# A change to a kernel

A Trainium2 kernel in raw Bass. Each change is traced through the code before it is run; then its result is given, and at the end why.

## The kernel

This version passes the check below. Parts that the changes do not touch are left out, as marked.

~~~python
from contextlib import ExitStack
import concourse.bass as bass
from concourse import mybir
ALU = mybir.AluOpType
ACT = mybir.ActivationFunctionType
AX = mybir.AxisListType
F32 = mybir.dt.float32
BF16 = mybir.dt.bfloat16
U8 = mybir.dt.uint8
P = 128
GB = 4
T = GB * P
EPS = 1e-5
NEG = -1.0e30
TAPS = 4
NS = 16
NH, DH = 16, 64
EA, KA = 8, 2
ED, KD = 15, 3
DTR = 8
LEAK = 0.01
CLAMP = 30.0
WORK = 5
SENT = -1.0
def head_at(pos):
    quad, j = divmod(pos, 4)
    return 8 * (quad // 2) + 2 * j + quad % 2
class Steps:
    def __init__(self, sem, names):
        self.sem, self.names, self.no, self.next = sem, names, {n: i for i, n in enumerate(names)}, 0
        assert len(self.no) == len(names)
    def done(self, name):
        assert self.names[self.next] == name, (self.names[self.next], name)
        self.next = (self.next + 1) % len(self.names)
        return self.sem, 1
    def at(self, name, g=0):
        return self.sem, g * len(self.names) + self.no[name] + 1
class WorkBanks:
    def __init__(self, uses, before=()):
        n = len(uses)
        assert len(set(uses)) == n and n >= WORK
        self.last = uses[-WORK:]
        self.bank = {u: (i - n) % WORK for i, u in enumerate(uses)}
        self.prev = {}
        holder = {i: (u, True) for i, u in enumerate(before)}
        for u in uses:
            self.prev[u] = holder.get(self.bank[u])
            holder[self.bank[u]] = (u, False)
SHIFT = {"mix": 3, "pre": 2, "scan": 2, "att": 1, "ffn": 0}
# ... lines 50 to 75 left out
      for item in [("scan", f"h{s}"), *a, ("scan", f"d{s}"), *b, ("scan", f"r{s}"), *c]],
# ... lines 77 to 113 left out
DVE_STEPS = {
    "mix": {"lgA": ["lg"], "router": router_steps(KA), **{f"m{k}": [f"lk{k}", f"gu{k}", f"h{k}"] for k in range(4)}, "m4": ["lk4", "h4"],
            "norm": NORM_V},
    "pre": {"bc": ["bc_r", "bc_lo"], "d": ["cl0", "cl1"], "sp": ["de0", "de1", "du"]},
    "scan": {"start": ["drive0"], **{f"h{s}": [f"state{s}"] for s in range(NS)},
             **{f"d{s}": [f"drive{s + 1}"] for s in range(NS - 1)}, **{f"r{s}": [f"read{s}"] for s in range(NS)}},
# ... lines 120 to 122 left out
    "ffn": {"norm": NORM_V, "lgD": ["lg"], "router": router_steps(KD), **{f"e{e}": [f"c{e}"] for e in range(ED)}, "fin": ["out"]},
}
POOL_STEPS = {
    "pre": {"xy": ["xy"]},
# ... lines 127 to 133 stand in the diff
    return [step for st, item in SCHEDULE if st == stage for step in table[stage].get(item, [])]
def body_uses(stages):
    return [(st, u) for st, item in SCHEDULE if st in stages and st != "scan"
            for u in PE_STEPS[st].get(item, []) if not u.startswith("acc")]
def mixture_block_kernel(nc, A, out):
    x, cond_64, fside, mask = A["x"], A["cond_64"], A["fside_16xSxS_0"], A["mask_BxS_bk0"]
    NB = x.shape[0]
    NG = NB // GB
    assert x.shape[1] == P and x.shape[2] == P and NB % GB == 0
    with ExitStack() as ctx:
        def sb(name, shape, dt=F32):
            return ctx.enter_context(nc.sbuf_tensor(name, shape, dt))
        def sem(name):
            return ctx.enter_context(nc.semaphore(name))
        work = [ctx.enter_context(nc.psum_tensor(f"work{i}", [P, 512], F32)) for i in range(WORK)]
# ... lines 149 to 151 left out
        ident = sb("ident", [P, P])
        ident_bf = sb("ident_bf", [P, P], BF16)
        ones_row = sb("ones_row", [1, P])
        ones_bf = sb("ones_bf", [P, P], BF16)
        eps_col = sb("eps_col", [P, 1])
        sel_bc = sb("sel_bc", [96, 32], BF16)
        sel_a = sb("sel_a", [3 * EA, EA, 64], BF16)
        sel_d = sb("sel_d", [P, ED], BF16)
        w_gate = sb("w_gate", [P, EA, 64])
        w_up = sb("w_up", [P, EA, 64])
        w_down = sb("w_down", [P, 4, P])
        sw_gate = sb("sw_gate", [P, P])
        sw_up = sb("sw_up", [P, P])
        sw_down = sb("sw_down", [P, P])
        wt_n = sb("wt_n", [EA, P])
        wg_n = sb("wg_n", [EA, 64])
        cond_n = sb("cond_n", [NB, 64])
        wt_t = sb("wt_t", [P, EA])
        wg_t = sb("wg_t", [64, EA])
        cond_t = sb("cond_t", [64, NB])
        cond_logits = sb("cond_logits", [P, NB, EA])
        conv_w = sb("conv_w", [P, 2, TAPS])
        conv_t = sb("conv_t", [P, TAPS, 2, P])
        res_t = sb("res_t", [P, 2, P])
        out_t = sb("out_t", [P, 2, P])
        xp_t = sb("xp_t", [P, 2, 104])
        dtw_t = sb("dtw_t", [104, 2, P])
        a_neg = sb("a_neg", [P, 2, NS])
        cols = sb("cols", [P, 12])
        conv_b, dt_b, d_skip = cols[:, 0:2], cols[:, 2:4], cols[:, 4:6]
        ln_g, ln_b, g_in, g_out, sb1, sb2 = (cols[:, i:i + 1] for i in range(6, 12))
        w_q = sb("w_q", [P, NH * DH])
        w_k2 = sb("w_k2", [P, 2, DH])
        w_vn = sb("w_vn", [P, DH + NH])
        null_sum = sb("null_sum", [P, NH])
        null_v = sb("null_v", [P, 1])
        vn_row = sb("vn_row", [1, DH + NH])
        w_o = sb("w_o", [P, 8, P])
        o_row = sb("o_row", [1, P])
        bias = sb("bias", [P, NH, P])
        mask_u8 = sb("mask_u8", [P, T], U8)
        r_w = sb("r_w", [P, ED])
        r_b = sb("r_b", [1, ED])
        f_w1 = sb("f_w1", [P, ED, P])
        f_w2 = sb("f_w2", [P, ED, P])
        fs_w1 = sb("fs_w1", [P, P])
        fs_w2 = sb("fs_w2", [P, P])
        f_b1 = sb("f_b1", [P, ED])
        eb2_p = sb("eb2_p", [3 * ED, 3, P], BF16)
        x_n = sb("x_n", [P, GB, P])
        x_t = sb("x_t", [P, T])
        stats = {st: sb(f"stats_{st}", [P, GB, 6]) for st in ("mix", "att", "ffn")}
        mv = {st: sb(f"mv_{st}", [P, GB, 2]) for st in ("mix", "att", "ffn")}
        rstd = {st: sb(f"rstd_{st}", [P, GB]) for st in ("mix", "att", "ffn")}
        xn_n = {st: sb(f"xn_n_{st}", [P, GB, P]) for st in ("mix", "att", "ffn")}
# ... lines 207 to 212 left out
        pr = {"mix": sb("pr_mix", [P, GB, 16]), "ffn": sb("pr_ffn", [P, GB, 24])}
# ... lines 214 to 217 left out
        cw3 = {st: sb(f"cw3_{st}", [P, GB, P], BF16) for st in both}
        cw3_t = {"mix": sb("cw3_t_mix", [3 * EA, T], BF16), "ffn": sb("cw3_t_ffn", [3 * ED, T], BF16)}
# ... lines 220 to 223 left out
        xn_t = sb("xn_t", [P, GB, TAPS - 1 + P])
# ... lines 225 to 231 left out
        decay = sb("decay", [P, 2, 2 * T])
        chain = sb("chain", [P, 3, 2 * T])
# ... lines 234 to 239 left out
        v_a = sb("v_a", [P, GB, DH + 1])
        s_null = sb("s_null", [P, GB, NH])
        key_mask = sb("key_mask", [P, T], BF16)
        sc = sb("sc", [P, 2, NH, P])
# ... lines 244 to 246 left out
        den = sb("den", [P, NH])
        o_n = sb("o_n", [P, NH, DH])
        o_t = sb("o_t", [P, 8, P])
        a_n = sb("a_n", [P, GB, P])
        xf_t = sb("xf_t", [P, T])
        fh = sb("fh", [P, 4, T])
        ff_t = fh[:, 0, :]
# ... lines 254 to 276 stand in the diff
        pe_mix, pe_pre, pe_scan, pe_att, pe_ffn = (pe_s[st] for st in STAGES)
        act_mix, act_pre, act_scan, act_att, act_ffn = (act_s[st] for st in STAGES)
# ... lines 279 to 286 stand in the diff
            **{f"wide{k}": (dve_mix, f"h{k}") for k in range(4)},
            "moe": (act_mix, "y"), "xnT": (act_mix, "xnT"),
            **{u: (act_pre, u) for u in ("u0", "u1", "r0", "r1")},
# ... lines 290 to 293 left out
            **{f"{w}_{b}": (act_att, f"{w}_{b}") for b in range(GB) for w in ("t0", "t1", "t2", "t3", "o0", "o1", "wo")},
            **{f"pv{i}_{b}": (dve_att, f"on{i}_{b}") for b in range(GB) for i in range(3)},
            "xfT": (act_ffn, "xfT"), "lgD": (dve_ffn, "lg"), "cwD": (act_ffn, "cw3"), "z15": (act_ffn, "h15"),
# ... lines 297 to 316 stand in the diff
            for i in range(LOOP[1], NG):
                body(i, banks_of[i], stages_of(i))
        block = ctx.enter_context(nc.Block())
        def row(ap):
            return ap.rearrange("(a n) -> a n", a=1)
        ip = A["L0_attn_in_proj_w"]
# ... lines 323 to 382 stand in the diff
                    if not first(g):
                        sp.wait_ge(*dve_att.at("mask", g - 1))
                    sp.dma_start(mask_u8[:], mask[bass.ds(g * GB, GB), :].rearrange("(o b) s -> o (b s)", o=1)
                                 .to_broadcast([P, T])).then_inc(mask_loaded, 16)
                if "mix" in stages:
                    g = i + SHIFT["mix"]
                    if not first(g):
                        sp.wait_ge(*pool_pre.at("xy", g - 1))
                    sp.dma_start(x_n[:], x[bass.ds(g * GB, GB), :, :].rearrange("b s d -> s b d")
                                 ).then_inc(x_loaded, 16)
                if "ffn" in stages:
                    g = i + SHIFT["ffn"]
# ... lines 395 to 413 stand in the diff
                for stage, item in SCHEDULE:
                    if stage not in stages or item not in POOL_STEPS.get(stage, {}):
                        continue
                    g = i + SHIFT[stage]
                    if item == "xy":
# ... lines 419 to 422 left out
                        pool.tensor_tensor(xy[:], x_n[:], y_n[:], ALU.add).then_inc(*pool_pre.done("xy"))
                    elif stage == "scan":
                        s = int(item[1:])
                        if s == 1:
# ... lines 427 to 429 left out
                            pool.tensor_tensor(y_sum[:], chain[:, 0, :], chain[:, 1, :],
                                               ALU.add).then_inc(*pool_scan.done("y1"))
                        else:
                            pool.wait_ge(*pool_scan.at(f"y{s - 1}", g))
                            pool.wait_ge(*dve_scan.at(f"read{s}", g))
                            pool.tensor_tensor(y_sum[:], y_sum[:], chain[:, s % 3, :],
                                               ALU.add).then_inc(*pool_scan.done(f"y{s}"))
                    else:
                        b = int(item[1:])
                        s = b % 2
                        pool.wait_ge(*dve_att.at(f"mn_{b}", g))
                        pool.tensor_tensor(p_null[:, s, :], s_null[:, b, :], smax[:, s, :],
# ... lines 442 to 478 stand in the diff
                act.activation(rstd[stage][:], mv[stage][:, :, 1], ACT.Ln, bias=eps_col[:]).then_inc(*mine.done("lnv"))
                act.wait_ge(*mine.at("lnv", g))
                act.activation(rstd[stage][:], rstd[stage][:], ACT.Exp, scale=-0.5).then_inc(*mine.done("rstd"))
            def weights_t(stage, use, n, src, g):
                act.wait_ge(*pe_s[stage].at(use, g))
                act.activation(cw3_t[stage][:], src[:].bitcast(BF16)[0:n, 0:T], copy).then_inc(*act_s[stage].done("cw3"))
            def mix(item, g, out_of):
                if item == "xT":
                    act.wait_ge(*pe_mix.at("xT", g))
                    act.activation(x_t[:], out_of("xT")[:], copy).then_inc(*act_mix.done("xT"))
                elif item == "router":
                    act.wait_ge(*dve_mix.at("ls", g))
                    act.activation(pr["mix"][:, :, 0:EA], lg["mix"][:, :, 0:EA], ACT.Exp,
                                   scale=0.5).then_inc(*act_mix.done("exp"))
# ... lines 493 to 513 left out
            def pre(item, g, out_of):
                if item in ("su0", "su1"):
# ... lines 516 to 519 left out
                    act.activation(u_c[:, h, :], out_of(f"u{h}")[:], ACT.Silu,
                                   bias=conv_b[:, h:h + 1]).then_inc(*act_pre.done(f"u{h}"))
# ... lines 522 to 554 left out
            def att(item, g, out_of):
# ... lines 556 to 560 left out
                elif item[0] == "q":
                    k = int(item[1:])
                    act.wait_ge(*pe_att.at(f"q{k}", g))
                    act.activation(q_t[:, k, :], out_of(f"q{k}")[:], copy,
                                   scale=DH ** -0.5).then_inc(*act_att.done(f"q{k}"))
# ... lines 566 to 595 left out
            def ffn(item, g, out_of):
# ... lines 597 to 611 left out
                elif item == "z15":
                    act.wait_ge(*pe_ffn.at("z15", g))
                    act.activation(fh[:, 3, :], out_of("z15")[:], ACT.Relu, bias=sb1).then_inc(*act_ffn.done("h15"))
                elif item in FFN_EXPERTS:
# ... lines 616 to 621 left out
                    act.activation(fh[:, e % 3, :], out_of(f"z{e}")[:], ACT.Relu,
                                   bias=f_b1[:, e:e + 1]).then_inc(*act_ffn.done(f"h{e}"))
                elif item == "fin":
                    act.wait_ge(*pe_ffn.at("acc14", g))
                    act.activation(ff_t, ffn_sum[:], ACT.Identity, bias=sb2).then_inc(*act_ffn.done("ff"))
            todo = {"mix": mix, "pre": pre, "scan": scan, "att": att, "ffn": ffn}
            def body(i, banks, stages):
# ... lines 629 to 669 stand in the diff
                    dve.bn_stats(stats[stage][:, b, :], src[:, b, :]).then_inc(*mine.done(f"st{b}"))
                dve.wait_ge(*mine.at(f"st{GB - 1}", g))
                dve.memset(gap[:, gaps:gaps + 1], 0.0)
                for b in range(GB):
                    dve.bn_aggr(mv[stage][:, b, :], stats[stage][:, b, :]).then_inc(*mine.done(f"mv{b}"))
                dve.wait_ge(*others.at("rstd", g))
                for b in range(GB):
                    dve.tensor_scalar(xn_n[stage][:, b, :], src[:, b, :], mv[stage][:, b, 0:1], rstd[stage][:, b:b + 1],
                                      ALU.subtract, ALU.mult).then_inc(*mine.done(f"xn{b}"))
            def router(stage, g, E, K, gaps):
# ... lines 680 to 684 left out
                dve.tensor_reduce(mx_[:], lg_[:, :, 0:E], AX.X, ALU.max).then_inc(*mine.done("mx"))
# ... lines 686 to 699 left out
                dve.tensor_tensor(cw_[:, :, 0:E], pr_[:, :, 0:E], rest_[:, :, 0:E], ALU.subtract).then_inc(*mine.done("sel"))
# ... lines 701 to 724 left out
                    dve.tensor_tensor(lg["mix"][:, :, 0:EA], out_of("lgA")[:, 0:GB * EA].rearrange("p (b e) -> p b e", b=GB),
                                      cond_logits[:, bass.ds(g * GB, GB), :], ALU.add).then_inc(*dve_mix.done("lg"))
# ... lines 727 to 854 left out
            def ffn(item, g, out_of):
# ... lines 856 to 860 left out
                    dve.tensor_copy(lg["ffn"][:, :, 0:ED],
                                    out_of("lgD")[:, 0:GB * ED].rearrange("p (b e) -> p b e", b=GB)
                                    ).then_inc(*dve_ffn.done("lg"))
                elif item == "router":
                    router("ffn", g, ED, KD, 5)
                elif item in FFN_EXPERTS:
# ... lines 867 to 869 left out
                    dve.tensor_tensor(fh[:, e % 3, :], fh[:, e % 3, :], out_of(f"cw{e}")[:],
                                      ALU.mult).then_inc(*dve_ffn.done(f"c{e}"))
                elif item == "fin":
                    dve.wait_ge(*pe_ffn.at("fin", g))
                    dve.wait_ge(*act_ffn.at("keep", g))
                    dve.tensor_tensor(x2_kept[:], out_of("fin")[:].rearrange("p (b d) -> p b d", b=GB), x2_kept[:],
                                      ALU.add).then_inc(*dve_ffn.done("out"))
            todo = {"mix": mix, "pre": pre, "scan": scan, "att": att, "ffn": ffn}
            def body(i, banks, stages):
# ... lines 879 to 933 stand in the diff
                for b in range(GB):
                    ins = pe.transpose(seq(o, b), src[:, b, :], ident[:])
                return ins
            def parts_to_rows(o, parts):
                for b in range(GB):
                    ins = pe.transpose(o[:].bitcast(BF16)[:, b * P:(b + 1) * P], parts[:, b, :], ident_bf[:])
# ... lines 940 to 942 left out
            def mix(item, g, claim):
                if item == "xT":
                    pe.wait_ge(x_loaded, 16 * (g + 1))
                    to_features(claim("xT"), x_n).then_inc(*pe_mix.done("xT"))
# ... lines 947 to 1100 left out
            def ffn(item, g, claim):
# ... lines 1102 to 1122 left out
                elif item == "acc-1":
# ... lines 1124 to 1129 left out
                    pe.matmul(ffn_sum[:], fs_w2[:], fh[:, 3, :], start=False, stop=False).then_inc(*pe_ffn.done("acc-1"))
                elif item in FFN_EXPERTS:
                    e = int(item[1:])
                    product(claim(f"z{e}"), f_w1[:, e, :], xf_t[:]).then_inc(*pe_ffn.done(f"z{e}"))
# ... lines 1134 to 1137 left out
                elif item == "acc14":
                    accumulate(ED - 1)
                elif item == "fin":
                    o = claim("fin")
                    pe.wait_ge(*act_ffn.at("ff", g))
                    for b in range(GB):
                        ins = pe.transpose(seq(o, b), seq(ff_t, b), ident[:])
# ... lines 1145 to 1159 stand in the diff
    from concourse import mybir as _mybir
    from concourse.bass_utils import run_bass_kernel_spmd as _run
    nc = _bacc.Bacc("TRN2", target_bir_lowering=False, num_devices=1)
    arrays, args = {}, {}
    for name, value in inputs.items():
        a = _np.ascontiguousarray(value)
# ... lines 1166 to 1172 left out
~~~

## The check

Each version is built for the chip and then run in the instruction-level simulator with its race detector on. The run must end, and the outputs must be finite and agree with the reference within bounds. A version can fail by a data race, a semaphore race, a deadlock, NaN or inf, wrong values, a read of memory that it has not written, or a refusal by the build. The simulator fills memory that was never written with NaN and refuses most reads of bytes that still belong to an earlier tile. The race detector takes semaphore waits and drains, with what follows from them, as order. Queue order serves between TensorE's matmuls and transposes, except in the row-tile case below; on another engine it does not order a compute instruction's write after an earlier compute instruction's read, whatever the distance. It also counts as data races, when nothing orders them, two engines on one PSUM bank and 32-partition quadrant, reads included; two matmuls from different row tiles of one tiling mode into one bank and quadrant; and two Pool instructions in which different Q7 cores both read or both write the same 16 partitions, the cores being counted from each operand's start partition. A wait on an engine's compute instruction covers its earlier compute instructions. Most reads of SBUF or PSUM bytes last written under another tensor's name are refused, padding included.

## Change 1, to the kernel above

~~~diff
--- before.py
+++ after.py
@@ -127,7 +127,7 @@
     "scan": {f"r{s}": [f"y{s}"] for s in range(1, NS)},
     "att": {f"S{b}": [f"null_{b}", f"sub_{b}"] for b in range(GB)},
 }
-SETUP_USES = ["s_conv0", "s_conv1", "s_res", "s_out", "s_xp", "s_dt", "s_small", "s_cond", "s_crow"]
+SETUP_USES = {-3: ["s_small", "s_cond"], -2: ["s_conv0", "s_conv1", "s_res", "s_xp", "s_dt"], -1: ["s_out", "s_crow"]}
 def first(g):
     return isinstance(g, int) and g == 0
 def in_order(table, stage):
@@ -254,23 +254,25 @@
         idn = sc[:, 1, 0, :]
         eb2_r, eb_rest = sc[0:3 * ED, 1, 1, :], sc[0:3 * ED, 1, 2, :]
         null_k = sc[:, 1, 3, 0:DH]
+        cond_prod = sc[0:64, 1, 4:6, :].rearrange("p a n -> p (a n)")[:, 0:NB * EA].rearrange("p (b e) -> p b e", b=NB)
+        ones_64 = sc[0:64, 1, 6, :]
+        null_prod = sc[:, 1, 8:16, :].rearrange("p a n -> p (a n)").rearrange("p (h d) -> p h d", h=NH)
         in_n = sc[:, 0, 0:4, :]
         out_n = sc[:, 0, 4:6, :]
         xp_n = sc[0:104, 0, 6:8, :]
         dtw_n = sc[:, 0, 8:10, 0:104]
         conv_sc = chain[:, 0, :].rearrange("p (k h m) -> p k h m", k=TAPS, h=2)
-        null_prod = chain[:, 1, :].rearrange("p (h d) -> p h d", h=NH)
-        loaded = sem("loaded")
+        loaded = [sem(f"loaded{i}") for i in range(3)]
         consts = sem("consts")
         x_loaded = sem("x_loaded")
         mask_loaded = sem("mask_loaded")
         stored = sem("stored")
-        act_set = Steps(sem("act_set"), ["a_exp", "ident_bf", "a_neg", "conv0", "conv1", "res", "out", "xp", "dt",
-                                         "wt", "wg", "cond", "logits", "crow", "eb_hi", "eb_mid"])
-        dve_set = Steps(sem("dve_set"), [f"conv{i}" for i in range(8)]
-                        + ["idn0", "idn1", "sel_bc", "ida0", "ida1", "sel_a", "idd0", "idd1", "sel_d",
-                           "null_p", "null_s"] + [f"wn{i}" for i in range(4)] + ["neg_v", "eb_r", "eb_lo"])
-        pe_set = Steps(sem("pe_set"), list(SETUP_USES))
+        act_set = Steps(sem("act_set"), ["ident_bf", "wt", "wg", "cond", "logits", "a_exp", "a_neg", "conv0", "conv1",
+                                         "res", "xp", "dt", "out", "crow", "eb_hi", "eb_mid"])
+        dve_set = Steps(sem("dve_set"), ["idn0", "idn1", "sel_bc", "ida0", "ida1", "sel_a", "idd0", "idd1", "sel_d", "prod"]
+                        + [f"conv{i}" for i in range(8)] + ["null_p", "null_s"] + [f"wn{i}" for i in range(4)]
+                        + ["neg_v", "eb_r", "eb_lo"])
+        pe_set = Steps(sem("pe_set"), [use for part in SETUP_USES.values() for use in part])
         pe_s, act_s, dve_s, pool_s = (
             {st: Steps(sem(f"{name}_{st}"), in_order(table, st)) for st in STAGES if st in table}
             for name, table in (("pe", PE_STEPS), ("act", ACT_STEPS), ("dve", DVE_STEPS), ("pool", POOL_STEPS)))
@@ -279,8 +281,8 @@
         dve_mix, dve_pre, dve_scan, dve_att, dve_ffn = (dve_s[st] for st in STAGES)
         pool_pre, pool_scan, pool_att = (pool_s[st] for st in ("pre", "scan", "att"))
         released = {
-            **{u: (act_set, n) for u, n in zip(SETUP_USES, ["conv0", "conv1", "res", "out", "xp", "dt", "cond",
-                                                            "logits", "crow"])},
+            **{f"s_{n}": (act_set, n) for n in ("conv0", "conv1", "res", "out", "xp", "dt", "crow")},
+            "s_small": (act_set, "cond"), "s_cond": (act_set, "logits"),
             "xT": (act_mix, "xT"), "lgA": (dve_mix, "lg"), "cwA": (act_mix, "cw3"),
             **{f"gate{k}": (dve_mix, f"lk{k}") for k in range(5)},
             **{f"up{k}": (dve_mix, f"gu{k}") for k in range(4)}, "up4": (dve_mix, "h4"),
@@ -297,20 +299,21 @@
             **{f"z{e}": (act_ffn, f"h{e}") for e in range(ED)}, **{f"cw{e}": (dve_ffn, f"c{e}") for e in range(ED)},
             "fin": (dve_ffn, "out"),
         }
-        set_banks = WorkBanks(SETUP_USES)
         def stages_of(i):
             return tuple(st for st in STAGES if 0 <= i + SHIFT[st] < NG)
         LOOP = (1, NG - 3)
         assert all(stages_of(i) == STAGES for i in range(*LOOP))
         banks_of = {}
-        before = [("set", u) for u in set_banks.last]
+        before = ()
         for i in [*range(-3, LOOP[0] + 1), *range(LOOP[1], NG)]:
             if i == LOOP[0]:
                 assert before == body_uses(STAGES)[-WORK:]
-            banks_of[i] = WorkBanks(body_uses(stages_of(i)), before)
+            banks_of[i] = WorkBanks([("set", u) for u in SETUP_USES.get(i, [])] + body_uses(stages_of(i)), before)
             before = banks_of[i].last
-        def run_bodies(eng, body):
+        def run_bodies(eng, setup, body):
             for i in range(-3, LOOP[0]):
+                if setup and i in SETUP_USES:
+                    setup(i)
                 body(i, banks_of[i], stages_of(i))
             with eng.Fori(*LOOP) as i:
                 body(i, banks_of[LOOP[0]], STAGES)
@@ -323,60 +326,73 @@
         xp = A["L0_attn_x_proj_w"]
         wkv = A["L0_cond2_Wkv"]
         wo = A["L0_cond2_Wo"]
-        loads = [
-            (in_n, ip.rearrange("(t p) f -> p t f", p=P)),
-            (conv_w[:], A["L0_attn_conv_w"].rearrange("(h p) o k -> p h (o k)", p=P)),
-            (w_gate[:], A["L0_cond_w_gate"].rearrange("e h m -> h e m")),
-            (w_up[:], A["L0_cond_w_up"].rearrange("e h m -> h e m")),
-            (w_down[:], A["L0_cond_w_down"].rearrange("e m h -> (e m) h").rearrange("(k p) h -> p k h", p=P)),
-            (sw_gate[:], A["L0_cond_sw_gate"]),
-            (sw_up[:], A["L0_cond_sw_up"]),
-            (sw_down[:], A["L0_cond_sw_down"]),
-            (wt_n[:], A["L0_cond_wt"]),
-            (wg_n[:], A["L0_cond_wg"]),
-            (cond_n[:], cond_64),
-            (out_n, A["L0_attn_out_proj_w"].rearrange("e (h p) -> e h p", h=2)),
-            (a_neg[:], A["L0_attn_A_log"].rearrange("(h p) s -> p h s", p=P)),
-            (w_q[:], A["L0_cond2_Wq"]),
-            (w_k2[:, 0, :], wkv[:, 0:DH]),
-            (w_k2[:, 1, :], wkv[:, 0:DH]),
-            (w_vn[:, 0:DH], wkv[:, DH:2 * DH]),
-            (null_k, cond_64[0:1, :].to_broadcast([P, DH])),
-            (null_v[0:DH, :], cond_64[1, :].rearrange("(p a) -> p a", a=1)),
-            (null_v[DH:P, :], cond_64[1, :].rearrange("(p a) -> p a", a=1)),
-            (vn_row[:, 0:DH], cond_64[1:2, :]),
-            (r_w[:], A["L0_ffn_router_W"]),
-            (r_b[:], row(A["L0_ffn_router_b"])),
-            (f_w1[:], A["L0_ffn_eW1"].rearrange("e d h -> d e h")),
-            (f_w2[:], A["L0_ffn_eW2"].rearrange("e h d -> h e d")),
-            (fs_w1[:], A["L0_ffn_sW1"]),
-            (fs_w2[:], A["L0_ffn_sW2"]),
-            (f_b1[:], A["L0_ffn_eb1"].rearrange("e h -> h e")),
-        ]
-        for i in range(3):
-            loads.append((xp_n[32 * i:32 * i + 2 * NS], xp[DTR:DTR + 2 * NS, :].rearrange("r (h p) -> r h p", h=2)))
-            loads.append((eb2_r[ED * i:ED * i + ED, :], A["L0_ffn_eb2"]))
-        loads.append((xp_n[96:104], xp[0:DTR, :].rearrange("r (h p) -> r h p", h=2)))
-        loads.append((dtw_n[:, :, 96:104], A["L0_attn_dt_proj_w"].rearrange("(h p) r -> p h r", p=P)))
-        for i, name in ((0, "L0_attn_conv_b"), (2, "L0_attn_dt_proj_b"), (4, "L0_attn_D")):
-            loads.append((cols[:, i:i + 2], A[name].rearrange("(h p) -> p h", p=P)))
-        for i, name in ((6, "L0_attn_ln_g"), (7, "L0_attn_ln_b"), (8, "L0_cond2_g_in"), (9, "L0_cond2_g_out"),
-                        (10, "L0_ffn_sb1"), (11, "L0_ffn_sb2")):
-            loads.append((cols[:, i:i + 1], A[name].rearrange("(p a) -> p a", a=1)))
+        loads = {
+            -3: [
+                (wt_n[:], A["L0_cond_wt"]),
+                (wg_n[:], A["L0_cond_wg"]),
+                (cond_n[:], cond_64),
+                (w_gate[:], A["L0_cond_w_gate"].rearrange("e h m -> h e m")),
+                (w_up[:], A["L0_cond_w_up"].rearrange("e h m -> h e m")),
+                (sw_gate[:], A["L0_cond_sw_gate"]),
+                (sw_up[:], A["L0_cond_sw_up"]),
+                (w_down[:], A["L0_cond_w_down"].rearrange("e m h -> (e m) h").rearrange("(k p) h -> p k h", p=P)),
+                (sw_down[:], A["L0_cond_sw_down"]),
+                *[(cols[:, i:i + 1], A[name].rearrange("(p a) -> p a", a=1))
+                  for i, name in ((6, "L0_attn_ln_g"), (7, "L0_attn_ln_b"))],
+            ],
+            -2: [
+                (in_n, ip.rearrange("(t p) f -> p t f", p=P)),
+                (conv_w[:], A["L0_attn_conv_w"].rearrange("(h p) o k -> p h (o k)", p=P)),
+                (a_neg[:], A["L0_attn_A_log"].rearrange("(h p) s -> p h s", p=P)),
+                *[(xp_n[32 * i:32 * i + 2 * NS], xp[DTR:DTR + 2 * NS, :].rearrange("r (h p) -> r h p", h=2))
+                  for i in range(3)],
+                (xp_n[96:104], xp[0:DTR, :].rearrange("r (h p) -> r h p", h=2)),
+                (dtw_n[:, :, 96:104], A["L0_attn_dt_proj_w"].rearrange("(h p) r -> p h r", p=P)),
+                *[(cols[:, i:i + 2], A[name].rearrange("(h p) -> p h", p=P))
+                  for i, name in ((0, "L0_attn_conv_b"), (2, "L0_attn_dt_proj_b"), (4, "L0_attn_D"))],
+                *[(cols[:, i:i + 1], A[name].rearrange("(p a) -> p a", a=1))
+                  for i, name in ((8, "L0_cond2_g_in"), (9, "L0_cond2_g_out"), (10, "L0_ffn_sb1"),
+                                  (11, "L0_ffn_sb2"))],
+            ],
+            -1: [
+                (out_n, A["L0_attn_out_proj_w"].rearrange("e (h p) -> e h p", h=2)),
+                (w_q[:], A["L0_cond2_Wq"]),
+                (w_k2[:, 0, :], wkv[:, 0:DH]),
+                (w_k2[:, 1, :], wkv[:, 0:DH]),
+                (w_vn[:, 0:DH], wkv[:, DH:2 * DH]),
+                (null_k, cond_64[0:1, :].to_broadcast([P, DH])),
+                (null_v[0:DH, :], cond_64[1, :].rearrange("(p a) -> p a", a=1)),
+                (null_v[DH:P, :], cond_64[1, :].rearrange("(p a) -> p a", a=1)),
+                (vn_row[:, 0:DH], cond_64[1:2, :]),
+                (r_w[:], A["L0_ffn_router_W"]),
+                (r_b[:], row(A["L0_ffn_router_b"])),
+                (f_w1[:], A["L0_ffn_eW1"].rearrange("e d h -> d e h")),
+                (f_w2[:], A["L0_ffn_eW2"].rearrange("e h d -> h e d")),
+                (fs_w1[:], A["L0_ffn_sW1"]),
+                (fs_w2[:], A["L0_ffn_sW2"]),
+                (f_b1[:], A["L0_ffn_eb1"].rearrange("e h -> h e")),
+                *[(eb2_r[ED * i:ED * i + ED, :], A["L0_ffn_eb2"]) for i in range(3)],
+            ],
+        }
         for quad in range(4):
             h0 = head_at(4 * quad)
-            loads.append((bias[:, 4 * quad:4 * quad + 4, :], fside[h0:h0 + 7:2, :, :].rearrange("h i j -> i h j")))
-            loads.append((vn_row[:, DH + 4 * quad:DH + 4 * quad + 4], row(A["L0_cond2_null_attn_bias"])[:, h0:h0 + 7:2]))
+            loads[-1].append((bias[:, 4 * quad:4 * quad + 4, :], fside[h0:h0 + 7:2, :, :].rearrange("h i j -> i h j")))
+            loads[-1].append((vn_row[:, DH + 4 * quad:DH + 4 * quad + 4],
+                              row(A["L0_cond2_null_attn_bias"])[:, h0:h0 + 7:2]))
         for pos in range(NH):
             h = head_at(pos)
-            loads.append((w_o[DH * (pos % 2):DH * (pos % 2) + DH, pos // 2, :], wo[h * DH:(h + 1) * DH, :]))
-        ALL_LOADED = 16 * len(loads)
+            loads[-1].append((w_o[DH * (pos % 2):DH * (pos % 2) + DH, pos // 2, :], wo[h * DH:(h + 1) * DH, :]))
+        def all_loaded(part):
+            return loaded[part + 3], 16 * len(loads[part])
         CONSTS = 14
+        BIAS = CONSTS + 1
         @block.sync
         def _(sp):
-            with nc.allow_non_contiguous_dma(reason="vectors of a value a partition, once"):
-                for dst, src in loads:
-                    sp.dma_start(dst, src).then_inc(loaded, 16)
+            def setup(part):
+                with nc.allow_non_contiguous_dma(reason="vectors of a value a partition, once"):
+                    for p in {-3: [-3], -2: [-2, -1], -1: []}[part]:
+                        for dst, src in loads[p]:
+                            sp.dma_start(dst, src).then_inc(loaded[p + 3], 16)
             def body(i, banks, stages):
                 if "att" in stages:
                     g = i + SHIFT["att"]
@@ -395,19 +411,19 @@
                     sp.wait_ge(*dve_ffn.at("out", g))
                     sp.dma_start(out[bass.ds(g * GB, GB), :, :].rearrange("b s d -> s b d"), x2_kept[:]
                                  ).then_inc(stored, 16)
-            run_bodies(sp, body)
+            run_bodies(sp, setup, body)
             sp.wait_ge(stored, 16 * NG)
         @block.gpsimd
         def _(pool):
             pool.memset(ident[:], 0.0).then_inc(consts, 1)
-            for t, v in ((ones_row, 1.0), (ones_bf, 1.0), (eps_col, EPS), (pr["mix"], SENT), (pr["ffn"], SENT),
-                         (xn_t, 0.0), (cw3["mix"], 0.0), (cw3["ffn"], 0.0), (v_a, 1.0), (decay, 0.0)):
-                pool.memset(t[:], v).then_inc(consts, 1)
-            pool.memset(dtw_n[:, :, 0:96], 0.0).then_inc(consts, 1)
             pool.wait_ge(consts, 1)
             pool.affine_select(out=ident[:], in_=ident[:], compare_op=ALU.not_equal, fill=1.0, base=0,
                                pattern=[[-1, P]], channel_multiplier=1).then_inc(consts, 1)
-            pool.wait_ge(loaded, ALL_LOADED)
+            for t, v in ((ones_row[:], 1.0), (ones_64, 1.0), (ones_bf[:], 1.0), (eps_col[:], EPS), (pr["mix"][:], SENT),
+                         (pr["ffn"][:], SENT), (xn_t[:], 0.0), (cw3["mix"][:], 0.0), (cw3["ffn"][:], 0.0), (v_a[:], 1.0),
+                         (decay[:], 0.0), (dtw_n[:, :, 0:96], 0.0)):
+                pool.memset(t, v).then_inc(consts, 1)
+            pool.wait_ge(*all_loaded(-1))
             pool.affine_select(out=bias[:], in_=bias[:], compare_op=ALU.is_ge, fill=NEG, base=0,
                                pattern=[[0, NH], [-1, P]], channel_multiplier=1).then_inc(consts, 1)
             def body(i, banks, stages):
@@ -442,37 +458,42 @@
                                            ALU.subtract).then_inc(*pool_att.done(f"null_{b}"))
                         pool.tensor_tensor(sc[:, s], sc[:, s], smax[:, s, :].unsqueeze(2).to_broadcast([P, NH, P]),
                                            ALU.subtract).then_inc(*pool_att.done(f"sub_{b}"))
-            run_bodies(pool, body)
+            run_bodies(pool, None, body)
         @block.scalar
         def _(act):
             copy = ACT.Copy
             act.preload_act_table_set("natural_log_exp_and_others")
-            act.wait_ge(loaded, ALL_LOADED)
-            act.wait_ge(consts, CONSTS)
-            act.activation(a_neg[:], a_neg[:], ACT.Exp).then_inc(*act_set.done("a_exp"))
-            act.activation(ident_bf[:], ident[:], copy).then_inc(*act_set.done("ident_bf"))
-            act.wait_ge(*act_set.at("a_exp"))
-            act.activation(a_neg[:], a_neg[:], copy, scale=-1.0).then_inc(*act_set.done("a_neg"))
             flat = conv_t[:].rearrange("p k h m -> p (k h m)")
-            for use, step, dst, src in (
-                    ("s_conv0", "conv0", flat[:, 0:512], work[set_banks.bank["s_conv0"]][:]),
-                    ("s_conv1", "conv1", flat[:, 512:1024], work[set_banks.bank["s_conv1"]][:]),
-                    ("s_res", "res", res_t[:].rearrange("p h m -> p (h m)"), work[set_banks.bank["s_res"]][:, 0:256]),
-                    ("s_out", "out", out_t[:].rearrange("p h m -> p (h m)"), work[set_banks.bank["s_out"]][:, 0:256]),
-                    ("s_xp", "xp", xp_t[:].rearrange("p h m -> p (h m)"), work[set_banks.bank["s_xp"]][:, 0:208]),
-                    ("s_dt", "dt", dtw_t[96:104].rearrange("p h m -> p (h m)"),
-                     work[set_banks.bank["s_dt"]][96:104, 0:256]),
-                    ("s_small", "wt", wt_t[:], work[set_banks.bank["s_small"]][:, 0:EA]),
-                    ("s_small", "wg", wg_t[:], work[set_banks.bank["s_small"]][0:64, 128:128 + EA]),
-                    ("s_small", "cond", cond_t[:], work[set_banks.bank["s_small"]][0:64, 256:256 + NB]),
-                    ("s_cond", "logits", cond_logits[:].rearrange("p b e -> p (b e)"),
-                     work[set_banks.bank["s_cond"]][:, 0:NB * EA]),
-                    ("s_crow", "crow", o_row[:], work[set_banks.bank["s_crow"]][0:1, 0:P])):
-                act.wait_ge(*pe_set.at(use))
-                act.activation(dst, src, copy).then_inc(*act_set.done(step))
-            act.activation(eb2_p[:, 0, :], eb2_r, copy).then_inc(*act_set.done("eb_hi"))
-            act.wait_ge(*dve_set.at("eb_r"))
-            act.activation(eb2_p[:, 1, :], eb_rest, copy).then_inc(*act_set.done("eb_mid"))
+            copies = {
+                -3: [("s_small", "wt", wt_t[:], (slice(0, P), slice(0, EA))),
+                     ("s_small", "wg", wg_t[:], (slice(0, 64), slice(128, 128 + EA))),
+                     ("s_small", "cond", cond_t[:], (slice(0, 64), slice(256, 256 + NB))),
+                     ("s_cond", "logits", cond_logits[:].rearrange("p b e -> p (b e)"), (slice(0, P), slice(0, NB * EA)))],
+                -2: [("s_conv0", "conv0", flat[:, 0:512], (slice(0, P), slice(0, 512))),
+                     ("s_conv1", "conv1", flat[:, 512:1024], (slice(0, P), slice(0, 512))),
+                     ("s_res", "res", res_t[:].rearrange("p h m -> p (h m)"), (slice(0, P), slice(0, 256))),
+                     ("s_xp", "xp", xp_t[:].rearrange("p h m -> p (h m)"), (slice(0, P), slice(0, 208))),
+                     ("s_dt", "dt", dtw_t[96:104].rearrange("p h m -> p (h m)"), (slice(96, 104), slice(0, 256)))],
+                -1: [("s_out", "out", out_t[:].rearrange("p h m -> p (h m)"), (slice(0, P), slice(0, 256))),
+                     ("s_crow", "crow", o_row[:], (slice(0, 1), slice(0, P)))],
+            }
+            def setup(part):
+                act.wait_ge(*all_loaded(part))
+                if part == -3:
+                    act.wait_ge(consts, CONSTS)
+                    act.activation(ident_bf[:], ident[:], copy).then_inc(*act_set.done("ident_bf"))
+                elif part == -2:
+                    act.activation(a_neg[:], a_neg[:], ACT.Exp).then_inc(*act_set.done("a_exp"))
+                    act.wait_ge(*act_set.at("a_exp"))
+                    act.activation(a_neg[:], a_neg[:], copy, scale=-1.0).then_inc(*act_set.done("a_neg"))
+                for use, step, dst, (rows, columns) in copies[part]:
+                    act.wait_ge(*pe_set.at(use))
+                    act.activation(dst, work[banks_of[part].bank[("set", use)]][rows, columns],
+                                   copy).then_inc(*act_set.done(step))
+                if part == -1:
+                    act.activation(eb2_p[:, 0, :], eb2_r, copy).then_inc(*act_set.done("eb_hi"))
+                    act.wait_ge(*dve_set.at("eb_r"))
+                    act.activation(eb2_p[:, 1, :], eb_rest, copy).then_inc(*act_set.done("eb_mid"))
             def normalise(stage, g):
                 dve, mine = dve_s[stage], act_s[stage]
                 act.wait_ge(*dve.at(f"mv{GB - 1}", g))
@@ -629,41 +650,50 @@
                 for stage, item in SCHEDULE:
                     if stage in stages:
                         todo[stage](item, i + SHIFT[stage], lambda use: work[banks.bank[(stage, use)]])
-            run_bodies(act, body)
+            run_bodies(act, setup, body)
         @block.vector
         def _(dve):
-            dve.wait_ge(loaded, ALL_LOADED)
-            dve.wait_ge(consts, CONSTS)
-            for i in range(8):
-                k, h = divmod(i, 2)
-                dve.tensor_scalar(conv_sc[:, k, h, :], in_n[:, h, :], conv_w[:, h, k:k + 1], None,
-                                  ALU.mult).then_inc(*dve_set.done(f"conv{i}"))
-            for tag, n, sel, width in (("n", 32, sel_bc[:], 0), ("a", EA, sel_a[:], 64), ("d", ED, sel_d[0:3 * ED, :], 0)):
-                dve.tensor_tensor(idn[0:3 * n, 0:n], ident[0:3 * n, 0:n], ident[0:3 * n, n:2 * n],
-                                  ALU.add).then_inc(*dve_set.done(f"id{tag}0"))
-                dve.wait_ge(*dve_set.at(f"id{tag}0"))
-                dve.tensor_tensor(idn[0:3 * n, 32:32 + n], idn[0:3 * n, 0:n], ident[0:3 * n, 2 * n:3 * n],
-                                  ALU.add).then_inc(*dve_set.done(f"id{tag}1"))
-                dve.wait_ge(*dve_set.at(f"id{tag}1"))
-                src = idn[0:3 * n, 32:32 + n]
-                name = {"n": "sel_bc", "a": "sel_a", "d": "sel_d"}[tag]
-                dve.tensor_copy(sel, src.unsqueeze(2).to_broadcast([3 * n, n, width]) if width else src
-                                ).then_inc(*dve_set.done(name))
-                dve.wait_ge(*dve_set.at(name))
-            dve.tensor_tensor(null_prod, w_q[:].rearrange("p (h d) -> p h d", h=NH),
-                              null_k.unsqueeze(1).to_broadcast([P, NH, DH]), ALU.mult).then_inc(*dve_set.done("null_p"))
-            dve.wait_ge(*dve_set.at("null_p"))
-            dve.tensor_reduce(null_sum[:], null_prod, AX.X, ALU.add).then_inc(*dve_set.done("null_s"))
-            dve.wait_ge(*dve_set.at("null_s"))
-            for quad in range(4):
-                h0 = head_at(4 * quad)
-                dve.tensor_scalar(w_vn[:, DH + 4 * quad:DH + 4 * quad + 4], null_sum[:, h0:h0 + 7:2], DH ** -0.5, None,
-                                  ALU.mult).then_inc(*dve_set.done(f"wn{quad}"))
-            dve.tensor_scalar(vn_row[:, 0:DH], vn_row[:, 0:DH], -1.0, None, ALU.mult).then_inc(*dve_set.done("neg_v"))
-            dve.wait_ge(*act_set.at("eb_hi"))
-            dve.tensor_tensor(eb_rest, eb2_r, eb2_p[:, 0, :], ALU.subtract).then_inc(*dve_set.done("eb_r"))
-            dve.wait_ge(*act_set.at("eb_mid"))
-            dve.tensor_tensor(eb2_p[:, 2, :], eb_rest, eb2_p[:, 1, :], ALU.subtract).then_inc(*dve_set.done("eb_lo"))
+            def setup(part):
+                dve.wait_ge(*all_loaded(part))
+                {-3: setup_mix, -2: setup_scan, -1: setup_last}[part]()
+            def setup_mix():
+                dve.wait_ge(consts, CONSTS)
+                for tag, n, sel, width in (("n", 32, sel_bc[:], 0), ("a", EA, sel_a[:], 64), ("d", ED, sel_d[0:3 * ED, :], 0)):
+                    dve.tensor_tensor(idn[0:3 * n, 0:n], ident[0:3 * n, 0:n], ident[0:3 * n, n:2 * n],
+                                      ALU.add).then_inc(*dve_set.done(f"id{tag}0"))
+                    dve.wait_ge(*dve_set.at(f"id{tag}0"))
+                    dve.tensor_tensor(idn[0:3 * n, 32:32 + n], idn[0:3 * n, 0:n], ident[0:3 * n, 2 * n:3 * n],
+                                      ALU.add).then_inc(*dve_set.done(f"id{tag}1"))
+                    dve.wait_ge(*dve_set.at(f"id{tag}1"))
+                    src = idn[0:3 * n, 32:32 + n]
+                    name = {"n": "sel_bc", "a": "sel_a", "d": "sel_d"}[tag]
+                    dve.tensor_copy(sel, src.unsqueeze(2).to_broadcast([3 * n, n, width]) if width else src
+                                    ).then_inc(*dve_set.done(name))
+                    dve.wait_ge(*dve_set.at(name))
+                dve.wait_ge(*act_set.at("cond"))
+                dve.tensor_tensor(cond_prod, cond_t[:].unsqueeze(2).to_broadcast([64, NB, EA]),
+                                  wg_t[:].unsqueeze(1).to_broadcast([64, NB, EA]), ALU.mult).then_inc(*dve_set.done("prod"))
+            def setup_scan():
+                for i in range(8):
+                    k, h = divmod(i, 2)
+                    dve.tensor_scalar(conv_sc[:, k, h, :], in_n[:, h, :], conv_w[:, h, k:k + 1], None,
+                                      ALU.mult).then_inc(*dve_set.done(f"conv{i}"))
+            def setup_last():
+                dve.wait_ge(consts, BIAS)
+                dve.tensor_tensor(null_prod, w_q[:].rearrange("p (h d) -> p h d", h=NH),
+                                  null_k.unsqueeze(1).to_broadcast([P, NH, DH]), ALU.mult).then_inc(*dve_set.done("null_p"))
+                dve.wait_ge(*dve_set.at("null_p"))
+                dve.tensor_reduce(null_sum[:], null_prod, AX.X, ALU.add).then_inc(*dve_set.done("null_s"))
+                dve.wait_ge(*dve_set.at("null_s"))
+                for quad in range(4):
+                    h0 = head_at(4 * quad)
+                    dve.tensor_scalar(w_vn[:, DH + 4 * quad:DH + 4 * quad + 4], null_sum[:, h0:h0 + 7:2], DH ** -0.5, None,
+                                      ALU.mult).then_inc(*dve_set.done(f"wn{quad}"))
+                dve.tensor_scalar(vn_row[:, 0:DH], vn_row[:, 0:DH], -1.0, None, ALU.mult).then_inc(*dve_set.done("neg_v"))
+                dve.wait_ge(*act_set.at("eb_hi"))
+                dve.tensor_tensor(eb_rest, eb2_r, eb2_p[:, 0, :], ALU.subtract).then_inc(*dve_set.done("eb_r"))
+                dve.wait_ge(*act_set.at("eb_mid"))
+                dve.tensor_tensor(eb2_p[:, 2, :], eb_rest, eb2_p[:, 1, :], ALU.subtract).then_inc(*dve_set.done("eb_lo"))
             def normalise(stage, src, g, gaps):
                 mine, others = dve_s[stage], act_s[stage]
                 for b in range(GB):
@@ -879,55 +909,51 @@
                 for stage, item in SCHEDULE:
                     if stage in stages:
                         todo[stage](item, i + SHIFT[stage], lambda use: work[banks.bank[(stage, use)]])
-            run_bodies(dve, body)
+            run_bodies(dve, setup, body)
         @block.tensor
         def _(pe):
-            pe.wait_ge(loaded, ALL_LOADED)
-            pe.wait_ge(consts, CONSTS)
-            def set_claim(use):
-                if set_banks.prev[use]:
-                    steps, name = released[set_banks.prev[use][0]]
-                    pe.wait_ge(*steps.at(name))
-                return work[set_banks.bank[use]]
-            for i in range(2):
-                o = set_claim(f"s_conv{i}")
-                pe.wait_ge(*dve_set.at(f"conv{4 * i + 3}"))
-                for j in range(4):
-                    k, h = divmod(4 * i + j, 2)
-                    ins = pe.transpose(o[:, j * P:(j + 1) * P], conv_sc[:, k, h, :], ident[:])
-                ins.then_inc(*pe_set.done(f"s_conv{i}"))
-            o = set_claim("s_res")
-            for h in range(2):
-                ins = pe.transpose(o[:, h * P:(h + 1) * P], in_n[:, 2 + h, :], ident[:])
-            ins.then_inc(*pe_set.done("s_res"))
-            o = set_claim("s_out")
-            for h in range(2):
-                ins = pe.transpose(o[:, h * P:(h + 1) * P], out_n[:, h, :], ident[:])
-            ins.then_inc(*pe_set.done("s_out"))
-            o = set_claim("s_xp")
-            for h in range(2):
-                ins = pe.transpose(o[:, h * 104:(h + 1) * 104], xp_n[:, h, :], ident[0:104, 0:104])
-            ins.then_inc(*pe_set.done("s_xp"))
-            o = set_claim("s_dt")
-            for h in range(2):
-                ins = pe.transpose(o[0:104, h * P:(h + 1) * P], dtw_n[:, h, :], ident[:])
-            ins.then_inc(*pe_set.done("s_dt"))
-            o = set_claim("s_small")
-            pe.transpose(o[:, 0:EA], wt_n[:], ident[0:EA, 0:EA])
-            pe.transpose(o[0:64, 128:128 + EA], wg_n[:], ident[0:EA, 0:EA])
-            pe.transpose(o[0:64, 256:256 + NB], cond_n[:], ident[0:NB, 0:NB]).then_inc(*pe_set.done("s_small"))
-            o = set_claim("s_cond")
-            pe.wait_ge(*act_set.at("cond"))
-            for b in range(NB):
-                ins = pe.matmul(o[:, b * EA:(b + 1) * EA], cond_t[:, b:b + 1].to_broadcast([64, P]), wg_t[:],
-                                start=True, stop=True)
-            ins.then_inc(*pe_set.done("s_cond"))
-            o = set_claim("s_crow")
-            for k in range(8):
-                ins = pe.matmul(o[0:1, 0:P], null_v[:], w_o[:, k, :], start=(k == 0), stop=(k == 7))
-            ins.then_inc(*pe_set.done("s_crow"))
-            pe.wait_ge(*act_set.at("eb_mid"))
-            pe.wait_ge(*dve_set.at("eb_lo"))
+            def take(i, banks, stage, use):
+                if banks.prev[(stage, use)]:
+                    (before, name), between = banks.prev[(stage, use)]
+                    steps, step = released[name]
+                    pe.wait_ge(*steps.at(step, 0 if before == "set" else i + SHIFT[before] - between))
+                return work[banks.bank[(stage, use)]]
+            def transposes(part, use, items):
+                o = set_claim(part, use)
+                for dst, src, n in items(o):
+                    ins = pe.transpose(dst, src, ident[0:n, 0:n])
+                ins.then_inc(*pe_set.done(use))
+            def set_claim(part, use):
+                return take(part, banks_of[part], "set", use)
+            def setup(part):
+                pe.wait_ge(*all_loaded(part))
+                if part == -3:
+                    pe.wait_ge(consts, CONSTS)
+                    transposes(part, "s_small", lambda o: ((o[:, 0:EA], wt_n[:], EA), (o[0:64, 128:128 + EA], wg_n[:], EA),
+                                                           (o[0:64, 256:256 + NB], cond_n[:], NB)))
+                    o = set_claim(part, "s_cond")
+                    pe.wait_ge(*dve_set.at("prod"))
+                    pe.matmul(o[:, 0:NB * EA], ones_64, cond_prod.rearrange("p b e -> p (b e)"), start=True,
+                              stop=True).then_inc(*pe_set.done("s_cond"))
+                elif part == -2:
+                    for i in range(2):
+                        pe.wait_ge(*dve_set.at(f"conv{4 * i + 3}"))
+                        transposes(part, f"s_conv{i}", lambda o: [
+                            (o[:, j * P:(j + 1) * P], conv_sc[:, (4 * i + j) // 2, (4 * i + j) % 2, :], P)
+                            for j in range(4)])
+                    transposes(part, "s_res", lambda o: [(o[:, h * P:(h + 1) * P], in_n[:, 2 + h, :], P) for h in range(2)])
+                    transposes(part, "s_xp", lambda o: [(o[:, h * 104:(h + 1) * 104], xp_n[:, h, :], 104)
+                                                        for h in range(2)])
+                    transposes(part, "s_dt", lambda o: [(o[0:104, h * P:(h + 1) * P], dtw_n[:, h, :], P)
+                                                        for h in range(2)])
+                else:
+                    transposes(part, "s_out", lambda o: [(o[:, h * P:(h + 1) * P], out_n[:, h, :], P) for h in range(2)])
+                    o = set_claim(part, "s_crow")
+                    for k in range(8):
+                        ins = pe.matmul(o[0:1, 0:P], null_v[:], w_o[:, k, :], start=(k == 0), stop=(k == 7))
+                    ins.then_inc(*pe_set.done("s_crow"))
+                    pe.wait_ge(*act_set.at("eb_mid"))
+                    pe.wait_ge(*dve_set.at("eb_lo"))
             def seq(t, b):
                 return t[:, b * P:(b + 1) * P]
             def to_features(o, src):
@@ -1145,15 +1171,10 @@
                     ins.then_inc(*pe_ffn.done("fin"))
             todo = {"mix": mix, "pre": pre, "scan": scan, "att": att, "ffn": ffn}
             def body(i, banks, stages):
-                def claim(stage, use):
-                    (before, name), between = banks.prev[(stage, use)]
-                    steps, step = released[name]
-                    pe.wait_ge(*steps.at(step, 0 if before == "set" else i + SHIFT[before] - between))
-                    return work[banks.bank[(stage, use)]]
                 for stage, item in SCHEDULE:
                     if stage in stages:
-                        todo[stage](item, i + SHIFT[stage], lambda use: claim(stage, use))
-            run_bodies(pe, body)
+                        todo[stage](item, i + SHIFT[stage], lambda use: take(i, banks, stage, use))
+            run_bodies(pe, setup, body)
 def kernel(**inputs):
     import numpy as _np
     import concourse.bacc as _bacc
~~~

### Trace

1. Hunks in order.
 - `SETUP_USES` becomes a dict by part: -3, -2 and -1.
 - New views of `sc`: `cond_prod`, `ones_64` and `null_prod` (moved from `chain`).
 - `loaded` becomes three semaphores. The `act_set`, `dve_set` and `pe_set` orders are rewritten.
 - The setup entries of `released` are spelled out. Setup uses join `banks_of`, and `run_bodies` calls `setup(i)` before bodies -3, -2 and -1.
 - The loads are split by part. `CONSTS` stays 14, with `BIAS` 15.
 - Pool memsets are reordered. ACT, DVE and PE setup is split, `s_cond` becomes one matmul, and `claim` becomes `take`.

2. Do the constants still count to 14? Pool issues the `ident` memset (1), the first `affine_select` (2), then 12 memsets: `ones_row`, `ones_64`, `ones_bf`, `eps_col`, two `pr`, `xn_t`, two `cw3`, `v_a`, `decay`, `dtw_n`. That is 14, and the bias select is 15. `pool.wait_ge(consts, 1)` sits where only the first increment exists. The printed reader of the 15th is `dve.wait_ge(consts, BIAS)`; the readers of `bias` are left out.

3. Do the `done` orders match?
 - ACT gives `ident_bf, wt, wg, cond, logits | a_exp, a_neg, conv0, conv1, res, xp, dt | out, crow, eb_hi, eb_mid`, which equals the list.
 - DVE gives nine `id*`/`sel_*` steps, `prod`, `conv0..7`, `null_p`, `null_s`, `wn0..3`, `neg_v`, `eb_r`, `eb_lo`, which also matches.
 - PE follows the dict order. No assertion fires.

4. Do the new `sc` views overlap? In slot 1, `idn` is row 0, eb rows 1 and 2, `null_k` row 3, `cond_prod` rows 4-5, `ones_64` row 6, and `null_prod` rows 8-15 (1024 = 16*64). Slot 0 holds rows 0-9 as before. They are disjoint. `cond_prod` needs NB*8 <= 256; NB is not printed, so nothing can be held against it.

5. Is the `s_cond` matmul right? `ones_64` is [64,128] and `cond_prod` is [64, NB*EA], so each output row is the sum over 64 of `cond_t * wg_t`: the old logits on every partition. PE waits `prod`, DVE's `prod` waits `act_set.at("cond")`, and PE has waited `CONSTS` for `ones_64`. The operands are in SBUF and the output is in PSUM.

6. Do the loads arrive without a cycle? SP issues part -3, then the x load of body -3 (g = 0, no wait), then parts -2 and -1, and only then waits on `xy` for g 0 in body -2. Pool waits part -1 before that `xy`, and those loads are already issued. Each part has its own semaphore and every waiter asks for the full total of that part, which is the count at which the Trainium skill's DMA page says all data has landed.

7. Banks. For -3, `before = ()`, so the first five uses have `prev` None and `take` skips the wait. At the end of each list the last five uses sit in banks 0..4, and the next list reads `before[i]` as bank i. A part -2 claim held by a mix use waits at g = -2+3-1 = 0; part -1 waits mix g = 1. At i = 1, `before == body_uses(STAGES)[-WORK:]` holds because body 0 has all stages.

8. Waits removed: formerly PE ended all setup with `pe.wait_ge(*act_set.at("eb_mid"))` and `eb_lo`, which covered every ACT and DVE setup write before any body. Which replacement exists in each part?
 - Part -3: PE waits `prod`, which covers `sel_*`. Through DVE's wait on `cond` it covers `ident_bf`, `wt` and `wg`. `cond_logits` is read on DVE, and ACT's x_t copy follows `logits` on ACT, so a wait reaching that copy covers it.
 - Part -1: the old two waits remain, covering `out_t`, `o_row`, `w_vn` and `eb2_p`.
 - Part -2: PE issues the transposes and ends after `s_dt`, with no wait on `act_set`.

9. What then orders PE's reads of `conv_t` in body -2 after ACT's `conv0` and `conv1` copies? The remaining route is the bank claim. Part -2 has exactly five setup uses, `s_conv0, s_conv1, s_res, s_xp, s_dt`, filling five banks. The first five body claims therefore wait, in turn, `conv0`, `conv1`, `res`, `xp`, `dt`.

10. Which use claims first? Body -2 has mix (g 1), pre and scan (g 0), and scan claims nothing here. Mix's `xT` waits on an x load that SP issues after `pool_pre.at("xy", 0)`, a pre item of this same body, so pre work naturally leads; `u0` heads the printed pre uses. SCHEDULE's opening lines are left out, so this order is likely but not shown.

11. With `u0` first, PE waits only `conv0`. `conv0` fills `flat[:, 0:512]`, taps 0 and 1 for both halves; taps 2 and 3 come from `flat[:, 512:1024]`, step `conv1`. A four-tap `u0` needs both. Its other input, `xn_t` of g 0, comes from `act_mix` in body -3, which precedes these ACT copies and so gives no order. PE's waits for `conv3` and `conv7` on DVE do not reach them either. Nothing printed orders PE's read of taps 2 and 3 after ACT's `conv1` write. The `u0` code itself is among the left-out lines.

12. Remaining reads in body -2. Reads that depend on `u_c` follow `act_pre` u0, later on ACT than all of part -2, which covers `xp_t`, `dtw_t` and `a_neg`. `r0` as third claim would wait `res`. `chain[:, 0]` is rewritten by DVE only after PE output that follows the transposes. The columns of `cols` loaded in part -2 are not columns 6 and 7 of part -3.

13. Weighing: counts, banks, shapes and loads hold. The weak place is part -2, where the blanket wait is gone and the bank claim of the first body use covers only half of `conv_t`. If `u0` leads the body, PE reads bytes ACT writes with no order between them, a race on SBUF. The forecast is that race, with doubt because the schedule's head and the `u0` item are not printed.

Verdict before the run: it fails with a data race (chance of passing: 42 in 100).

### Result

The version failed with a data race.

~~~text
RaceCondition: Single-core race (core 0)
WRITE(conv_t) without proper synchronization with prior op READ(conv_t) which is PE instruction #71, but this WRITE is only synchronized with PE instructions through #62.
Prior Instruction I-5584 :  PE Matmult out=[dt.float32@work4_set:[[512, 128], [1, 512]]] in=[dt.float32@xn_t_set+2:[[524, 128], [131, 4], [1, 128]], dt.float32@conv_t_set+512:[[1024, 128], [1, 128]]] start_tensor_calc=False stop_tensor_calc=False tile_size=(128, 128) tile_position=(0, 0) 
Current Instruction I-654 : ACT Activation wait:S[pe_set]>=4 out=[dt.float32@conv_t_set+512:[[1024, 128], [1, 512]]] in=[dt.float32@work0_set:[[512, 128], [1, 512]], 0, 1, 0] func=ActivationFunctionType.Copy  update:S[act_set]++1
~~~

## Trying a fix

Step 11 found this: ACT's `conv1` copy, at `pe_set` >= 4, writes `conv_t_set+512` while PE #71 reads it, ordered only through PE #62. PE must wait for `dt`, ACT's last part -2 step; a wait there covers every copy, whichever use claims first.

~~~diff
--- before.py
+++ after.py
@@ -947,4 +947,5 @@
                     transposes(part, "s_dt", lambda o: [(o[0:104, h * P:(h + 1) * P], dtw_n[:, h, :], P)
                                                         for h in range(2)])
+                    pe.wait_ge(*act_set.at("dt"))
                 else:
                     transposes(part, "s_out", lambda o: [(o[:, h * P:(h + 1) * P], out_n[:, h, :], P) for h in range(2)])
~~~

The wait orders every PE read in body -2 after ACT's `conv0`, `conv1`, `res`, `xp` and `dt` copies. It adds no increment and no cycle: ACT's copies need only `pe_set` steps that PE has already issued, plus loads issued by SP. Parts -3 and -1 already end in covering waits. The remaining risk is a second fault in body -2 or -1 behind left-out lines, such as an early reader of `out_t`; a pass is likelier than not. Chance of passing: 82 in 100.

The patched version passed the check.

The run confirms that PE's wait for `dt` closes the race and that no second fault shows in the check; the patched version was not run on a chip. The patch cures the fault and gives up PE's overlap of body -2 with ACT's last part -2 copies. The forecast's "need only `pe_set` steps" plus loads is false: ACT also passes `act.wait_ge(*act_set.at("a_exp"))`, its own step, which adds no cycle.

## Why change 1 failed

The check's rule decides: a wait on an engine's compute instruction covers its earlier compute instructions, never its later ones. Before the change, `pe.wait_ge(*act_set.at("eb_mid"))`, after every `conv_t` copy on ACT, protected these reads.

A chip could be harmed too: the Trainium skill's architecture page makes engines independent, ordered only by semaphores, so PE could use taps 2 and 3 not yet written. That harm is not run.

The trace in hindsight. Steps 8, 9 and 11 decided it, and they hold. Recounted, the 14 constants, the three step orders, the five setup uses of part -2 and the claim groups 0 and 1 stand as well.

Step 10 rested on the left-out head of the schedule and rightly called its order only likely; the message bears it out. ACT reads `s_conv1` from `work0`, so `s_conv0` was in `work4`, the bank the racing matmul writes. PE #62 is the last `s_conv1` transpose, and six more setup transposes follow it. At most three body instructions, #71 included, then remain, too few for the five other claims that a later turn on `work4` would need. So this matmul belongs to the first body claim, which waited only for `conv0`. The message does show a matmul that reads the second half of `conv_t`, which step 11 had to infer because the `u0` code is left out. Step 12's claim about `chain` also rested on left-out lines. The patched version passed with one wait added, so the check finds no fault in the rest of the change.

To carry over. When a setup that ended in one blanket wait is split into parts, list for each part the buffers another engine writes and find the wait that orders each first read. A PSUM bank claim covers the instruction that released that bank, earlier compute instructions on that engine, and whatever those had themselves waited for, never that engine's later instructions.
